# Ordering of the per-batch activation loads on the sync queue, in a hand-synchronised cross-attention and block-quantised FFN kernel

A Trainium2 kernel in raw Bass, reviewed for correctness before it was run.

## The reference

~~~python
import numpy as np
import jax
import jax.numpy as jnp
def _softmax(x, axis=-1):
    return jax.nn.softmax(x, axis=axis)
def _gelu(x):
    return jax.nn.gelu(x, approximate=True)
def _silu(x):
    return jax.nn.silu(x)
def _sigmoid(x):
    return jax.nn.sigmoid(x)
def _layernorm(x, axis=-1, eps=1e-05):
    m = jnp.mean(x, axis=axis, keepdims=True)
    v = jnp.var(x, axis=axis, keepdims=True)
    return (x - m) / jnp.sqrt(v + eps)
def _scatter_add(tgt, idx, src, axis=0):
    return tgt.at[idx].add(src)
def _segment_sum(src, seg, n):
    return jax.ops.segment_sum(src, seg, n)
kernel_name = 'mk_xattn_ffn_d1_seqx_r4_d18965'
def setup_inputs(seed: int=0):
    np.random.seed(seed)
    _w = jnp.asarray
    def _rec_inputs():
        import jax
        import jax.numpy as jnp
        _rk = jax.random.key(seed)
        x = 7.22e-05 + 1 * jax.random.normal(jax.random.fold_in(_rk, 1), (4, 512, 512), jnp.float32)
        _lenS = 512 - jax.random.randint(jax.random.fold_in(_rk, 7), (4,), 0, max(1, 512 // 4) + 1, jnp.int32)
        _lenS2 = 512 - jax.random.randint(jax.random.fold_in(_rk, 8), (4,), 0, max(1, 512 // 4) + 1, jnp.int32)
        _ctx_1024P = jax.random.normal(jax.random.fold_in(_rk, 11), (4, 16, 256), jnp.float32)
        _ctx_1024c = jax.random.dirichlet(jax.random.fold_in(_rk, 511), 0.3 * jnp.ones((16,), jnp.float32), (4, 512))
        _ctx_1024t = jnp.einsum('bsk,bkd->bsd', _ctx_1024c, _ctx_1024P)
        _ctx_1024t = _ctx_1024t * jax.lax.rsqrt(jnp.mean(jnp.square(_ctx_1024t)) + 1e-12) * 0.953939
        ctx_1024 = 2.81802e-05 + 1.00001 * (_ctx_1024t + 0.3 * jax.random.normal(jax.random.fold_in(_rk, 611), (4, 512, 256), jnp.float32))
        return (x, ctx_1024)
    x, ctx_1024 = _rec_inputs()
    def _L0_xattn_setup():
        import jax, jax.numpy as jnp
        import numpy as np
        key = jax.random.key(seed)
        ks = jax.random.split(key, 6)
        B, L, N, C, D = (8, 128, 512, 256, 128)
        return {'teacher_logits': jax.random.normal(ks[0], (B, L, N), dtype=jnp.float32), 'teacher_features': jax.random.normal(ks[1], (B, N, C), dtype=jnp.float32), 'Wq': jax.random.normal(ks[2], (D, C), dtype=jnp.float32) * (1.0 / np.sqrt(C)), 'bq': jnp.zeros((D,), dtype=jnp.float32), 'Wk': jax.random.normal(ks[3], (D, C), dtype=jnp.float32) * (1.0 / np.sqrt(C)), 'bk': jnp.zeros((D,), dtype=jnp.float32)}
    _L0_xattn_all = _L0_xattn_setup()
    _L0_xattn_in = {k: v for k, v in _L0_xattn_all.items() if k in ('Wq', 'bq', 'Wk', 'bk')}
    del _L0_xattn_all
    def _L0_ffn_setup():
        import jax, jax.numpy as jnp
        import numpy as np
        _FP8_MAX = 448.0
        _BLOCK = 32
        _EPS = 1e-30
        def _mx_dequant(t):
            rows, feat = t.shape
            blocks = t.reshape(rows, feat // _BLOCK, _BLOCK)
            max_abs = jnp.max(jnp.abs(blocks), axis=-1)
            scales = jnp.maximum(max_abs / _FP8_MAX, _EPS)
            q = (blocks / scales[..., None]).astype(jnp.float8_e4m3fn).astype(jnp.float32)
            return (q * scales[..., None]).reshape(rows, feat)
        def _mx_linear(x2d, w):
            return _mx_dequant(x2d) @ _mx_dequant(w).T
        key = jax.random.key(seed)
        k1, k2, k3, k4 = jax.random.split(key, 4)
        B, S, H, I = (2, 256, 512, 2048)
        return {'x': jax.random.normal(k1, (B, S, H), dtype=jnp.float32), 'gate_w': jax.random.normal(k2, (I, H), dtype=jnp.float32) * 0.02, 'up_w': jax.random.normal(k3, (I, H), dtype=jnp.float32) * 0.02, 'down_w': jax.random.normal(k4, (H, I), dtype=jnp.float32) * 0.02}
    _L0_ffn_all = _L0_ffn_setup()
    _L0_ffn_in = {k: v for k, v in _L0_ffn_all.items() if k in ('gate_w', 'up_w', 'down_w')}
    del _L0_ffn_all
    return {'x': x, 'ctx_1024': ctx_1024, 'L0_xattn_Wq': _L0_xattn_in['Wq'], 'L0_xattn_bq': _L0_xattn_in['bq'], 'L0_xattn_Wk': _L0_xattn_in['Wk'], 'L0_xattn_bk': _L0_xattn_in['bk'], 'L0_ffn_gate_w': _L0_ffn_in['gate_w'], 'L0_ffn_up_w': _L0_ffn_in['up_w'], 'L0_ffn_down_w': _L0_ffn_in['down_w']}
def reference(x, ctx_1024, L0_xattn_Wq, L0_xattn_bq, L0_xattn_Wk, L0_xattn_bk, L0_ffn_gate_w, L0_ffn_up_w, L0_ffn_down_w):
    import jax
    import jax.numpy as jnp
    def _L0_xattn_ref(teacher_logits, teacher_features, Wq, bq, Wk, bk):
        import jax, jax.numpy as jnp
        import numpy as np
        query = jnp.einsum('bnc,dc->bnd', teacher_features, Wq) + bq
        key = jnp.einsum('bnc,dc->bnd', teacher_features, Wk) + bk
        energy = jnp.einsum('bnd,bmd->bnm', query, key)
        attention = jax.nn.softmax(energy, axis=-1)
        x_m = jnp.einsum('bln,bmn->blm', teacher_logits, attention)
        return x_m
    def _L0_ffn_ref(x, gate_w, up_w, down_w):
        import jax, jax.numpy as jnp
        import numpy as np
        _FP8_MAX = 448.0
        _BLOCK = 32
        _EPS = 1e-30
        def _mx_dequant(t):
            rows, feat = t.shape
            blocks = t.reshape(rows, feat // _BLOCK, _BLOCK)
            max_abs = jnp.max(jnp.abs(blocks), axis=-1)
            scales = jnp.maximum(max_abs / _FP8_MAX, _EPS)
            q = (blocks / scales[..., None]).astype(jnp.float8_e4m3fn).astype(jnp.float32)
            return (q * scales[..., None]).reshape(rows, feat)
        def _mx_linear(x2d, w):
            return _mx_dequant(x2d) @ _mx_dequant(w).T
        B, S, H = x.shape
        x2d = x.reshape(B * S, H)
        gate = _mx_linear(x2d, gate_w)
        up = _mx_linear(x2d, up_w)
        h = jax.nn.silu(gate) * up
        out = _mx_linear(h, down_w)
        return out.reshape(B, S, H)
    x = x + _L0_xattn_ref(_layernorm(x, axis=-1), ctx_1024, L0_xattn_Wq, L0_xattn_bq, L0_xattn_Wk, L0_xattn_bk)
    x = x + _L0_ffn_ref(_layernorm(x, axis=-1), L0_ffn_gate_w, L0_ffn_up_w, L0_ffn_down_w)
    return x
_drawn_inputs = setup_inputs
def setup_inputs(seed=0):
    import zlib
    import numpy as np
    out = dict(_drawn_inputs(seed))
    spreads = {'L0_xattn_bq': (0.0, 0.1), 'L0_xattn_bk': (0.0, 0.1)}
    factors = {}
    for name, (base, spread) in spreads.items():
        noise = np.random.default_rng([zlib.crc32(name.encode()), seed]).standard_normal(out[name].shape)
        drawn = base * np.exp(spread * noise) if base else spread * noise
        out[name] = jnp.asarray(drawn.astype(out[name].dtype))
    for name, factor in factors.items():
        out[name] = (out[name] * factor).astype(out[name].dtype)
    return out
~~~

## The kernel before

This version failed with a semaphore race:

~~~text
SemaphoreRace: SP (I-89) increments semaphore 101:x_in from 16 to 32 and is not ordered after DVE (I-2412)'s wait for it >= 16, which can be met by SP (I-58) (incremented it to 16) and also by this update: on hardware the wait may pass after either.
~~~

~~~python
from contextlib import ExitStack
import concourse.bass as bass
from concourse import mybir
F32 = mybir.dt.float32
BF16 = mybir.dt.bfloat16
F16 = mybir.dt.float16
I32 = mybir.dt.int32
ALU = mybir.AluOpType
ACT = mybir.ActivationFunctionType
AX = mybir.AxisListType
P = 128
BLOCK = 32
FP8_MAX = 448.0
TINY = 1e-30
LN_EPS = 1e-5
MAGIC = float(2 ** 20)
MAGIC_FLOOR = 1.5 * 2 ** 14
EXPONENT_BITS = 0x7F800000
X_SCALE = float(2 ** 10)
ROOM = 64.0
STAGE1_STEPS = 26
SLOT_STEPS = 15
def xattn_ffn(nc, x, ctxT, wqT, bq, wkT, bk, gate_w, up_w, down_w, ident, out):
    B, L, H = x.shape
    C = ctxT.shape[1]
    I = gate_w.shape[0]
    LT = L // P
    HT = H // P
    CT = C // P
    IT = I // P
    CH = I // 512
    RT = B * LT
    UNIT = 2048
    GROUPS = UNIT // 512
    assert L == H == 512 and C % P == 0 and CH == B and HT == B and IT == 4 * GROUPS
    x_rows = x.rearrange("b (t p) h -> b p t h", p=P)
    out_rows = out.rearrange("b (t p) h -> (b t) p h", p=P)
    ctx_cols = ctxT.rearrange("b (t p) n -> b p t n", p=P)
    gate_rows = gate_w.rearrange("(c t p) h -> c p t h", p=P, t=4)
    up_rows = up_w.rearrange("(c t p) h -> c p t h", p=P, t=4)
    down_rows = down_w.rearrange("(c p) i -> c p i", p=P)
    with ExitStack() as stack:
        def sb(name, shape, dt):
            return stack.enter_context(nc.sbuf_tensor(name, shape, dt))
        def bank(name):
            return stack.enter_context(nc.psum_tensor(name, [P, 512], F32))
        def sem(name):
            return stack.enter_context(nc.semaphore(name))
        X = sb("X", [P, RT, H], F32)
        gu_hi = sb("gu_hi", [P, HT, 2, CH, 512], F16)
        gu_lo = sb("gu_lo", [P, HT, 2, CH, 512], F16)
        dn_hi = sb("dn_hi", [P, IT, H], F16)
        dn_lo = sb("dn_lo", [P, IT, H], F16)
        W = [sb(f"W{k}", [P, UNIT], F32) for k in range(3)]
        absW = sb("absW", [P, UNIT], BF16)
        AT = sb("AT", [P, HT, 512], F32)
        XT = sb("XT", [P, HT, 512], F32)
        probs = sb("probs", [P, LT, 512], F32)
        ctx_sb = sb("ctx_sb", [P, CT, 512], F32)
        qT = sb("qT", [P, 512], F32)
        kT = sb("kT", [P, 512], F32)
        xn = sb("xn", [P, 2, H], F32)
        wq_sb = sb("wq_sb", [P, CT, P], F32)
        wk_sb = sb("wk_sb", [P, CT, P], F32)
        bq_sb = sb("bq_sb", [P, 1], F32)
        bk_sb = sb("bk_sb", [P, 1], F32)
        idf = sb("idf", [P, P], F32)
        neg_id = sb("neg_id", [P, P], F16)
        NB = UNIT // BLOCK
        amax = sb("amax", [P, NB], F32)
        scale = sb("scale", [P, 3, NB], F32)
        rscale = sb("rscale", [P, NB], F32)
        dscale = sb("dscale", [P, NB], F32)
        smax = sb("smax", [P, 3], F32)
        umax = sb("umax", [P, 3], F32)
        pow2 = sb("pow2", [P, 1], F32)
        rpow2 = sb("rpow2", [P, 1], F32)
        unscale = sb("unscale", [P, 3, 4], F32)
        stats = sb("stats", [P, LT, 6], F32)
        mv = sb("mv", [P, LT, 2], F32)
        veps = sb("veps", [P, LT], F32)
        rstd = sb("rstd", [P, LT], F32)
        nmean = sb("nmean", [P, LT], F32)
        nmr = sb("nmr", [P, LT], F32)
        mhalf = sb("mhalf", [P, LT], F32)
        pool_idle = sb("pool_idle", [P, 1], F32)
        dve_idle = sb("dve_idle", [P, 1], F32)
        nmax = sb("nmax", [P, LT], F32)
        esum = sb("esum", [P, LT], F32)
        rsum = sb("rsum", [P, LT], F32)
        xstats = sb("xstats", [P, 6], F32)
        xmv = sb("xmv", [P, 2], F32)
        XB = H // BLOCK
        xamax = sb("xamax", [P, XB], F32)
        xscale = sb("xscale", [P, XB], F32)
        xrscale = sb("xrscale", [P, XB], F32)
        xdscale = sb("xdscale", [P, XB], F32)
        hpow2 = sb("hpow2", [P, 1], F32)
        odown = sb("odown", [P, 4], F32)
        h = W[0]
        hw = W[1]
        silu = probs
        hT_hi = AT[:, 0:2, :].bitcast(F16).rearrange("p a n -> p (a n)")
        hT_lo = AT[:, 2:4, :].bitcast(F16).rearrange("p a n -> p (a n)")
        xT_hi = XT[:, 0, :].bitcast(F16)[:, 0:512]
        xT_lo = XT[:, 0, :].bitcast(F16)[:, 512:1024]
        xw = XT[:, 1, :]
        absX = XT[:, 2, :].bitcast(BF16)[:, 0:512]
        G = [bank(f"G{i}") for i in range(4)]
        TB = [bank(f"TB{i}") for i in range(2)]
        AB = [bank(f"AB{i}") for i in range(2)]
        consts_in = sem("consts_in")
        x_in = sem("x_in")
        ctx_in = sem("ctx_in")
        w_in = [sem(f"w_in{k}") for k in range(3)]
        out_written = sem("out_written")
        dve_step = sem("dve_step")
        pool_step = sem("pool_step")
        const_ready = sem("const_ready")
        stats_ready = sem("stats_ready")
        rstd_ready = sem("rstd_ready")
        xn_ready = sem("xn_ready")
        att_ready = sem("att_ready")
        att_taken = sem("att_taken")
        energy_ready = sem("energy_ready")
        nmax_ready = sem("nmax_ready")
        exp_ready = sem("exp_ready")
        probs_ready = sem("probs_ready")
        xm_ready = sem("xm_ready")
        g_free = sem("g_free")
        smax_ready = sem("smax_ready")
        umax_ready = sem("umax_ready")
        wv_ready = sem("wv_ready")
        wabs_ready = sem("wabs_ready")
        wabs_used = sem("wabs_used")
        wd_ready = sem("wd_ready")
        turned = sem("turned")
        hi_ready = sem("hi_ready")
        rest_ready = sem("rest_ready")
        lo_ready = sem("lo_ready")
        xs_ready = sem("xs_ready")
        xr_ready = sem("xr_ready")
        xnorm_ready = sem("xnorm_ready")
        xv_ready = sem("xv_ready")
        xabs_ready = sem("xabs_ready")
        xd_ready = sem("xd_ready")
        x_turned = sem("x_turned")
        xhi_ready = sem("xhi_ready")
        xrest_ready = sem("xrest_ready")
        xlo_ready = sem("xlo_ready")
        gate_ready = sem("gate_ready")
        up_ready = sem("up_ready")
        silu_ready = sem("silu_ready")
        h_ready = sem("h_ready")
        hv_ready = sem("hv_ready")
        habs_ready = sem("habs_ready")
        hd_ready = sem("hd_ready")
        down_ready = sem("down_ready")
        down_taken = sem("down_taken")
        class Steps:
            def __init__(self, s):
                self.s, self.base, self.n, self.turn, self.each = s, 0, 0, 0, 0
            def done(self, instruction):
                instruction.then_inc(self.s, 1)
                self.n += 1
            @property
            def value(self):
                return self.turn * self.each + (self.base + self.n)
            def enter(self, turn, each):
                self.base, self.n, self.turn, self.each = self.base + self.n, 0, turn, each
            def leave(self, turns):
                assert self.n == self.each, (self.n, self.each)
                self.base, self.n, self.turn, self.each = self.base + turns * self.each, 0, 0, 0
        UNITS = 3 * B
        LAST = RT - 1
        def slots(eng, slot):
            slot(-1, gu=False, hidden=False, result=False)
            slot(0, hidden=False, result=False)
            slot(1, result=False)
            yield
            slot(LAST, rows=False)
            slot(LAST + 1, gu=False, rows=False)
            slot(LAST + 2, gu=False, rows=False, hidden=False)
        def unit_part(gu, dn, k, g, b):
            if k < 2:
                return gu[:, g, k, b, :]
            return dn[:, 4 * g:4 * g + 4, bass.ds(b * P, P)]
        block = stack.enter_context(nc.Block())
        @block.sync
        def _(sp):
            def loads(b, first):
                if not first:
                    sp.wait_ge(att_ready, 10 * b - 8)
                sp.dma_start(ctx_sb[:, :, :], ctx_cols[b]).then_inc(ctx_in, 16)
                sp.dma_start(X[:, bass.ds(b * LT, LT), :], x_rows[b]).then_inc(x_in, 16)
                for k, rows in enumerate((gate_rows, up_rows, down_rows)):
                    if not first:
                        sp.wait_ge(turned, 12 * b - 12 + 4 * k + 4)
                    dst = W[k][:, :] if k == 2 else W[k][:, :].rearrange("p (t n) -> p t n", n=H)
                    sp.dma_start(dst, rows[b]).then_inc(w_in[k], 16)
            for dst, src in ((wq_sb[:, :, :], wqT.rearrange("(t p) d -> p t d", p=P)),
                             (wk_sb[:, :, :], wkT.rearrange("(t p) d -> p t d", p=P)),
                             (bq_sb[:, :], bq), (bk_sb[:, :], bk), (idf[:, :], ident)):
                sp.dma_start(dst, src).then_inc(consts_in, 16)
            loads(0, True)
            with sp.Fori(1, B) as b:
                loads(b, False)
            with sp.Fori(0, RT) as r:
                sp.wait_ge(down_taken, r + 2)
                sp.dma_start(out_rows[r], X[:, r, :]).then_inc(out_written, 16)
            sp.wait_ge(out_written, 16 * RT)
        @block.gpsimd
        def _(pool):
            own = Steps(pool_step)
            def carry_wait():
                nc.gpsimd.tensor_tensor(pool_idle[:, :], mhalf[:, 0:1], mhalf[:, 0:1], ALU.mult)
            def inverse_std(m, n, ready):
                own.done(nc.gpsimd.tensor_scalar(veps[:, 0:n], m[:, :, 1], LN_EPS, 1.0, ALU.add, ALU.mult))
                own.done(nc.gpsimd.tensor_scalar(nmean[:, 0:n], m[:, :, 0], -1.0, 0.0, ALU.mult, ALU.add))
                pool.wait_ge(pool_step, own.value)
                own.done(nc.gpsimd.tensor_tensor(rstd[:, 0:n], veps[:, 0:n], mhalf[:, 0:n], ALU.pow))
                pool.wait_ge(pool_step, own.value)
                nc.gpsimd.tensor_tensor(nmr[:, 0:n], nmean[:, 0:n], rstd[:, 0:n], ALU.mult).then_inc(ready, 1)
            own.done(nc.gpsimd.memset(mhalf[:, :], -0.5))
            pool.wait_ge(pool_step, own.value)
            with pool.Fori(0, B) as b:
                own.enter(b, 3)
                pool.wait_ge(stats_ready, b + 1)
                carry_wait()
                inverse_std(mv, LT, rstd_ready)
                for k in range(3):
                    pool.wait_ge(smax_ready, 3 * b + (k + 1))
                    carry_wait()
                    nc.gpsimd.partition_all_reduce(umax[:, k:k + 1], smax[:, k:k + 1], P,
                                                   bass.bass_isa.ReduceOp.max).then_inc(umax_ready, 1)
                own.leave(B)
            with pool.Fori(0, RT) as r:
                own.enter(r, 3)
                pool.wait_ge(xs_ready, r + 1)
                carry_wait()
                inverse_std(xmv[:, :].unsqueeze(1), 1, xr_ready)
                own.leave(RT)
        @block.tensor
        def _(pe):
            def turn4(dst, tiles):
                for j, t in enumerate(tiles):
                    last = pe.matmul(dst[:, j * P:(j + 1) * P], t, idf[:, :], is_transpose=True,
                                     start=(j == 0), stop=(j == 3))
                return last
            def turn_group(n, tiles):
                which, count = n
                pe.wait_ge(lo_ready, count + 1)
                turn4(TB[which], tiles).then_inc(turned, 1)
            def subtract_hi(n, hi):
                which, count = n
                pe.wait_ge(hi_ready, count + 1)
                pe.matmul(TB[which][:, :], neg_id[:, :], hi, start=False, stop=True,
                          skip_group_check=True).then_inc(rest_ready, 1)
            pe.wait_ge(consts_in, 80)
            pe.wait_ge(const_ready, 1)
            with pe.Fori(0, B) as b:
                def att_bank(i):
                    pe.wait_ge(att_taken, 10 * b + (i + 1))
                    return AB[i % 2]
                pe.wait_ge(ctx_in, 16 * b + 16)
                for i, w in enumerate((wq_sb, wk_sb)):
                    dst = att_bank(i)
                    for t in range(CT):
                        last = pe.matmul(dst[:, :], w[:, t, :], ctx_sb[:, t, :], start=(t == 0), stop=(t == CT - 1))
                    last.then_inc(att_ready, 1)
                for lt in range(LT):
                    dst = att_bank(2 + lt)
                    pe.wait_ge(xn_ready, LT * b + (lt + 1))
                    turn4(dst, [xn[:, lt % 2, j * P:(j + 1) * P] for j in range(HT)]).then_inc(att_ready, 1)
                pe.wait_ge(att_taken, 10 * b + 4)
                for nt in range(LT):
                    pe.wait_ge(g_free, LT * b + (nt + 1))
                    pe.matmul(G[nt][:, :], qT[:, nt * P:(nt + 1) * P], kT[:, :],
                              start=True, stop=True).then_inc(energy_ready, 1)
                def turn_unit(k):
                    pe.wait_ge(wd_ready, 3 * b + (k + 1))
                    for pair in range(GROUPS // 2):
                        for g in (2 * pair, 2 * pair + 1):
                            if k < 2:
                                tiles = [W[k][:, t * H + g * P:t * H + (g + 1) * P] for t in range(4)]
                            else:
                                tiles = [W[k][:, (4 * g + t) * P:(4 * g + t + 1) * P] for t in range(4)]
                            turn_group((g % 2, 12 * b + (4 * k + g)), tiles)
                        for g in (2 * pair, 2 * pair + 1):
                            subtract_hi((g % 2, 12 * b + (4 * k + g)), unit_part(gu_hi, dn_hi, k, g, b))
                turn_unit(0)
                for nt in range(LT):
                    dst = att_bank(6 + nt)
                    pe.wait_ge(probs_ready, LT * b + (nt + 1))
                    turn4(dst, [probs[:, nt, j * P:(j + 1) * P] for j in range(HT)]).then_inc(att_ready, 1)
                pe.wait_ge(att_taken, 10 * b + 12)
                for lt in range(LT):
                    for j in range(HT):
                        last = pe.matmul(G[lt][:, :], XT[:, j, lt * P:(lt + 1) * P], AT[:, j, :],
                                         start=(j == 0), stop=(j == HT - 1))
                    last.then_inc(xm_ready, 1)
                turn_unit(1)
                turn_unit(2)
            N0 = 4 * UNITS
            def slot(r, gu=True, rows=True, hidden=True, result=True):
                def products(c):
                    if not (isinstance(r, int) and r == 0 and c < 2):
                        pe.wait_ge(h_ready, 4 * r + (c - 1))
                    for g, ready in ((0, gate_ready), (1, up_ready)):
                        dst = G[2 * (c % 2) + g]
                        n = 0
                        for j in range(HT):
                            for a, w in ((xT_hi, gu_hi), (xT_hi, gu_lo), (xT_lo, gu_hi)):
                                last = pe.matmul(dst[:, :], a[:, j * P:(j + 1) * P], w[:, j, g, c, :],
                                                 start=(n == 0), stop=(n == 3 * HT - 1))
                                n += 1
                        last.then_inc(ready, 1)
                def group(g):
                    return g % 2, 4 * r + (N0 - 4 + g)
                def turn(g):
                    turn_group(group(g), [hw[:, (4 * g + t) * P:(4 * g + t + 1) * P] for t in range(4)])
                def rest(g):
                    subtract_hi(group(g), hT_hi[:, g * 512:(g + 1) * 512])
                def down(g):
                    for part in range(2):
                        if part == 1:
                            pe.wait_ge(lo_ready, group(g)[1] + 3)
                        for j in range(4 * g, 4 * g + 4):
                            for a, w in ((((hT_hi, dn_hi), (hT_hi, dn_lo)), ((hT_lo, dn_hi),))[part]):
                                last = pe.matmul(AB[0][:, :], a[:, j * P:(j + 1) * P], w[:, j, :],
                                                 start=(g == 0 and part == 0 and j == 0 and w is dn_hi),
                                                 stop=(g == 3 and part == 1 and j == IT - 1))
                    return last
                if gu:
                    pe.wait_ge(xlo_ready, r + 1)
                    for c in range(3):
                        products(c)
                if hidden:
                    pe.wait_ge(hd_ready, r)
                    turn(0)
                    turn(1)
                if gu:
                    products(3)
                if hidden:
                    rest(0)
                    rest(1)
                if rows:
                    pe.wait_ge(xd_ready, r + 2)
                    turn4(AB[1], [xw[:, j * P:(j + 1) * P] for j in range(HT)]).then_inc(x_turned, 1)
                if hidden:
                    pe.wait_ge(down_taken, r)
                    down(0)
                    turn(2)
                    turn(3)
                if rows:
                    pe.wait_ge(xhi_ready, r + 2)
                    pe.matmul(AB[1][:, :], neg_id[:, :], xT_hi, start=False, stop=True,
                              skip_group_check=True).then_inc(xrest_ready, 1)
                if hidden:
                    down(1)
                    rest(2)
                    rest(3)
                    down(2)
                    down(3).then_inc(down_ready, 1)
            plan = slots(pe, slot)
            next(plan)
            with pe.Fori(2, LAST) as r:
                slot(r)
            next(plan, None)
        @block.scalar
        def _(act):
            def take(dst, src, ready, count, signal, **kw):
                act.wait_ge(ready, count)
                nc.scalar.activation(dst, src, kw.pop("func", ACT.Copy), **kw).then_inc(signal, 1)
            act.wait_ge(consts_in, 80)
            act.sem_inc(att_taken, 2)
            act.sem_inc(lo_ready, 2)
            with act.Fori(0, B) as b:
                act.wait_ge(rstd_ready, b + 1)
                act.wait_ge(x_in, 16 * b + 16)
                def normalize(lt):
                    nc.scalar.activation(xn[:, lt % 2, :], X[:, b * LT + lt, :], ACT.Identity,
                                         scale=rstd[:, lt:lt + 1], bias=nmr[:, lt:lt + 1]).then_inc(xn_ready, 1)
                def take_rows(lt):
                    take(XT[:, :, lt * P:(lt + 1) * P], AB[lt % 2][:, :].rearrange("p (j n) -> p j n", n=P),
                         att_ready, 10 * b + (lt + 3), att_taken)
                normalize(0)
                normalize(1)
                for dst, bias, i in ((qT, bq_sb, 0), (kT, bk_sb, 1)):
                    take(dst[:, :], AB[i][:, :], att_ready, 10 * b + (i + 1), att_taken,
                         func=ACT.Identity, bias=bias[:, 0:1])
                take_rows(0)
                take_rows(1)
                normalize(2)
                normalize(3)
                take_rows(2)
                take_rows(3)
                def unit_abs(k):
                    act.wait_ge(wabs_used, 3 * b + (k + 1))
                    act.wait_ge(wv_ready, 3 * b + (k + 1))
                    nc.scalar.activation(absW[:, :], W[k][:, :], ACT.Abs, scale=MAGIC).then_inc(wabs_ready, 1)
                def unit_split(k):
                    for pair in range(GROUPS // 2):
                        for what, ready, signal in (((gu_hi, dn_hi), turned, hi_ready), ((gu_lo, dn_lo), rest_ready, lo_ready)):
                            for g in (2 * pair, 2 * pair + 1):
                                src = TB[g % 2][:, :]
                                if k == 2:
                                    src = src.rearrange("p (j n) -> p j n", n=P)
                                take(unit_part(*what, k, g, b), src, ready, 12 * b + (4 * k + g + 1), signal)
                unit_abs(0)
                for nt in range(LT):
                    act.wait_ge(nmax_ready, LT * b + (nt + 1))
                    nc.scalar.activation(probs[:, nt, :], G[nt][:, :], ACT.Exp, bias=nmax[:, nt:nt + 1],
                                         accum_out=esum[:, nt:nt + 1]).then_inc(exp_ready, 1)
                unit_abs(1)
                unit_split(0)
                for nt in range(LT):
                    take(AT[:, :, nt * P:(nt + 1) * P], AB[nt % 2][:, :].rearrange("p (j n) -> p j n", n=P),
                         att_ready, 10 * b + (nt + 7), att_taken)
                unit_abs(2)
                unit_split(1)
                unit_split(2)
            N0 = 4 * UNITS
            def slot(r, gu=True, rows=True, hidden=True, result=True):
                def silu_of(c):
                    act.wait_ge(gate_ready, 4 * r + (c + 1))
                    nc.scalar.activation(silu[:, c % 2, :], G[2 * (c % 2)][:, :], ACT.Silu,
                                         scale=unscale[:, 0, c:c + 1]).then_inc(silu_ready, 1)
                def part(dst, g, ready, signal):
                    take(dst[:, g * 512:(g + 1) * 512], TB[g % 2][:, :], ready, 4 * r + (N0 - 3 + g), signal)
                if hidden:
                    act.wait_ge(hv_ready, r)
                    nc.scalar.activation(absW[:, :], hw[:, :], ACT.Abs, scale=MAGIC).then_inc(habs_ready, 1)
                if gu:
                    silu_of(0)
                    silu_of(1)
                if rows:
                    act.wait_ge(xr_ready, r + 2)
                    nc.scalar.activation(xn[:, 0, :], X[:, r + 1, :], ACT.Identity,
                                         scale=rstd[:, 0:1], bias=nmr[:, 0:1]).then_inc(xnorm_ready, 1)
                if gu:
                    silu_of(2)
                if hidden:
                    part(hT_hi, 0, turned, hi_ready)
                    part(hT_hi, 1, turned, hi_ready)
                if rows:
                    act.wait_ge(xv_ready, r + 2)
                    nc.scalar.activation(absX, xw, ACT.Abs, scale=MAGIC).then_inc(xabs_ready, 1)
                if gu:
                    silu_of(3)
                if hidden:
                    part(hT_lo, 0, rest_ready, lo_ready)
                    part(hT_lo, 1, rest_ready, lo_ready)
                if rows:
                    take(xT_hi, AB[1][:, :], x_turned, r + 2, xhi_ready)
                if hidden:
                    part(hT_hi, 2, turned, hi_ready)
                    part(hT_hi, 3, turned, hi_ready)
                if rows:
                    take(xT_lo, AB[1][:, :], xrest_ready, r + 2, xlo_ready)
                if hidden:
                    part(hT_lo, 2, rest_ready, lo_ready)
                    part(hT_lo, 3, rest_ready, lo_ready)
            plan = slots(act, slot)
            next(plan)
            with act.Fori(2, LAST) as r:
                slot(r)
            next(plan, None)
        @block.vector
        def _(dve):
            own = Steps(dve_step)
            def carry_wait():
                dve.tensor_copy(dve_idle[:, :], bq_sb[:, :])
            def then(instruction):
                own.done(instruction)
                dve.wait_ge(dve_step, own.value)
            def blocks(t):
                return t.rearrange("p (b k) -> p b k", k=BLOCK)
            def each_block(s):
                return s.unsqueeze(2).broadcast_to([P, s.shape[1], BLOCK])
            def block_scales(src, am, sc):
                then(dve.tensor_reduce(am, blocks(src), AX.X, ALU.max, apply_absolute_value=True))
                then(dve.tensor_scalar(sc, am, 1.0 / FP8_MAX, TINY, ALU.mult, ALU.max))
            def round_e4m3(v, av, last=None):
                then(dve.scalar_tensor_tensor(v, av, MAGIC_FLOOR, v, ALU.max, ALU.add))
                then(dve.scalar_tensor_tensor(v, av, MAGIC_FLOOR, v, ALU.max, ALU.subtract))
            def power_of_two(p2, rp2, largest):
                then(dve.tensor_scalar(p2.bitcast(I32), largest.bitcast(I32), EXPONENT_BITS, None, ALU.bitwise_and))
                then(dve.reciprocal(rp2, p2))
            dve.wait_ge(consts_in, 80)
            dve.tensor_scalar(neg_id[:, :], idf[:, :], -1.0, None, ALU.mult).then_inc(const_ready, 1)
            dve.sem_inc(g_free, LT)
            dve.sem_inc(wabs_used, 1)
            dve.sem_inc(down_taken, 1)
            with dve.Fori(0, B) as b:
                own.enter(b, STAGE1_STEPS)
                dve.wait_ge(x_in, 16 * b + 16)
                for lt in range(LT):
                    last = dve.bn_stats(stats[:, lt, :], X[:, b * LT + lt, :])
                then(last)
                carry_wait()
                for lt in range(LT):
                    last = dve.bn_aggr(mv[:, lt, :], stats[:, lt, :])
                last.then_inc(stats_ready, 1)
                def unit_scale(k):
                    dve.wait_ge(w_in[k], 16 * b + 16)
                    block_scales(W[k][:, :], amax[:, :], scale[:, k, :])
                    dve.tensor_reduce(smax[:, k:k + 1], scale[:, k, :], AX.X, ALU.max).then_inc(smax_ready, 1)
                    then(dve.reciprocal(rscale[:, :], scale[:, k, :]))
                    dve.tensor_tensor(blocks(W[k][:, :]), blocks(W[k][:, :]), each_block(rscale[:, :]),
                                      ALU.mult).then_inc(wv_ready, 1)
                def unit_round(k):
                    dve.wait_ge(umax_ready, 3 * b + (k + 1))
                    power_of_two(pow2[:, :], rpow2[:, :], umax[:, k:k + 1])
                    dve.tensor_scalar(unscale[:, k, bass.ds(b, 1)], pow2[:, :], 1.0 / ROOM,
                                      1.0 / X_SCALE if k < 2 else 1.0, ALU.mult, ALU.mult)
                    then(dve.tensor_scalar(dscale[:, :], scale[:, k, :], rpow2[:, 0:1], -ROOM, ALU.mult, ALU.mult))
                    dve.wait_ge(wv_ready, 3 * b + (k + 1))
                    dve.wait_ge(wabs_ready, 3 * b + (k + 1))
                    then(dve.scalar_tensor_tensor(W[k][:, :], absW[:, :], MAGIC_FLOOR, W[k][:, :], ALU.max, ALU.add))
                    dve.scalar_tensor_tensor(W[k][:, :], absW[:, :], MAGIC_FLOOR, W[k][:, :], ALU.max,
                                             ALU.subtract).then_inc(wabs_used, 1)
                    dve.wait_ge(wabs_used, 3 * b + (k + 2))
                    dve.tensor_tensor(blocks(W[k][:, :]), blocks(W[k][:, :]), each_block(dscale[:, :]),
                                      ALU.mult).then_inc(wd_ready, 1)
                unit_scale(0)
                for nt in range(LT):
                    dve.wait_ge(energy_ready, LT * b + (nt + 1))
                    dve.tensor_reduce(nmax[:, nt:nt + 1], G[nt][:, :], AX.X, ALU.max, negate=True).then_inc(nmax_ready, 1)
                unit_scale(1)
                unit_round(0)
                for nt in range(LT):
                    dve.wait_ge(exp_ready, LT * b + (nt + 1))
                    then(dve.reciprocal(rsum[:, nt:nt + 1], esum[:, nt:nt + 1]))
                    dve.tensor_scalar(probs[:, nt, :], probs[:, nt, :], rsum[:, nt:nt + 1], None,
                                      ALU.mult).then_inc(probs_ready, 1)
                unit_scale(2)
                unit_round(1)
                for lt in range(LT):
                    dve.wait_ge(xm_ready, LT * b + (lt + 1))
                    dve.tensor_tensor(X[:, b * LT + lt, :], X[:, b * LT + lt, :], G[lt][:, :],
                                      ALU.add).then_inc(g_free, 1)
                unit_round(2)
                own.leave(B)
            def slot(r, gu=True, rows=True, hidden=True, result=True):
                def hidden_of(c):
                    dve.wait_ge(silu_ready, 4 * r + (c + 1))
                    dve.wait_ge(up_ready, 4 * r + (c + 1))
                    dve.scalar_tensor_tensor(h[:, c * 512:(c + 1) * 512], G[2 * (c % 2) + 1][:, :],
                                             unscale[:, 1, c:c + 1], silu[:, c % 2, :],
                                             ALU.mult, ALU.mult).then_inc(h_ready, 1)
                if result:
                    dve.wait_ge(down_ready, r - 1)
                    for n in range(HT):
                        cols = slice(n * P, (n + 1) * P)
                        last = dve.scalar_tensor_tensor(X[:, r - 2, cols], AB[0][:, cols], odown[:, n:n + 1],
                                                        X[:, r - 2, cols], ALU.mult, ALU.add)
                    last.then_inc(down_taken, 1)
                if hidden:
                    then(dve.tensor_scalar(odown[:, :], unscale[:, 2, :], hpow2[:, 0:1], 1.0 / ROOM, ALU.mult, ALU.mult))
                    dve.wait_ge(habs_ready, r)
                    round_e4m3(hw[:, :], absW[:, :])
                    dve.tensor_tensor(blocks(hw[:, :]), blocks(hw[:, :]), each_block(dscale[:, :]),
                                      ALU.mult).then_inc(hd_ready, 1)
                if rows:
                    then(dve.bn_stats(xstats[:, :], X[:, r + 1, :]))
                    carry_wait()
                    dve.bn_aggr(xmv[:, :], xstats[:, :]).then_inc(xs_ready, 1)
                if gu:
                    hidden_of(0)
                    hidden_of(1)
                if rows:
                    dve.wait_ge(xnorm_ready, r + 2)
                    block_scales(xn[:, 0, :], xamax[:, :], xscale[:, :])
                    dve.tensor_scalar(xdscale[:, :], xscale[:, :], -X_SCALE, None, ALU.mult)
                    then(dve.reciprocal(xrscale[:, :], xscale[:, :]))
                    if not (isinstance(r, int) and r < 0):
                        dve.wait_ge(x_turned, r + 1)
                    dve.tensor_tensor(blocks(xw), blocks(xn[:, 0, :]), each_block(xrscale[:, :]),
                                      ALU.mult).then_inc(xv_ready, 1)
                if gu:
                    hidden_of(2)
                if rows:
                    dve.wait_ge(xabs_ready, r + 2)
                    round_e4m3(xw, absX)
                    dve.tensor_tensor(blocks(xw), blocks(xw), each_block(xdscale[:, :]), ALU.mult).then_inc(xd_ready, 1)
                if gu:
                    hidden_of(3)
                    dve.wait_ge(h_ready, 4 * r + 4)
                    block_scales(h[:, :], amax[:, :], scale[:, 0, :])
                    then(dve.tensor_reduce(smax[:, 0:1], scale[:, 0, :], AX.X, ALU.max))
                    power_of_two(hpow2[:, :], rpow2[:, :], smax[:, 0:1])
                    dve.tensor_scalar(dscale[:, :], scale[:, 0, :], rpow2[:, 0:1], -ROOM, ALU.mult, ALU.mult)
                    then(dve.reciprocal(rscale[:, :], scale[:, 0, :]))
                    if hidden:
                        dve.wait_ge(turned, 4 * r + 4 * UNITS)
                    dve.tensor_tensor(blocks(hw[:, :]), blocks(h[:, :]), each_block(rscale[:, :]),
                                      ALU.mult).then_inc(hv_ready, 1)
            plan = slots(dve, slot)
            next(plan)
            with dve.Fori(2, LAST) as r:
                own.enter(r - 2, SLOT_STEPS)
                slot(r)
                own.leave(LAST - 2)
            next(plan, None)
def kernel(x, ctx_1024, L0_xattn_Wq, L0_xattn_bq, L0_xattn_Wk, L0_xattn_bk, L0_ffn_gate_w, L0_ffn_up_w, L0_ffn_down_w):
    import numpy as np
    import concourse.bacc as bacc
    from concourse.bass_utils import run_bass_kernel_spmd
    arrays = {
        "x": np.ascontiguousarray(x),
        "ctxT": np.ascontiguousarray(np.transpose(ctx_1024, (0, 2, 1))),
        "wqT": np.ascontiguousarray(np.transpose(L0_xattn_Wq)),
        "bq": np.ascontiguousarray(np.reshape(L0_xattn_bq, (-1, 1))),
        "wkT": np.ascontiguousarray(np.transpose(L0_xattn_Wk)),
        "bk": np.ascontiguousarray(np.reshape(L0_xattn_bk, (-1, 1))),
        "gate_w": np.ascontiguousarray(L0_ffn_gate_w),
        "up_w": np.ascontiguousarray(L0_ffn_up_w),
        "down_w": np.ascontiguousarray(L0_ffn_down_w),
        "ident": np.eye(P, dtype=np.float32),
    }
    nc = bacc.Bacc("TRN2", target_bir_lowering=False, num_devices=1)
    args = [nc.dram_tensor(f"in_{n}", a.shape, mybir.dt.from_np(a.dtype), kind="ExternalInput").ap()
            for n, a in arrays.items()]
    out = nc.dram_tensor("out_y", arrays["x"].shape, F32, kind="ExternalOutput").ap()
    xattn_ffn(nc, *args, out)
    r = run_bass_kernel_spmd(nc, [{f"in_{n}": a for n, a in arrays.items()}], core_ids=[0])
    return r.results[0]["out_y"]
~~~

## The change

The sync engine streams context, activations and three weight units per batch, and all activation loads share the semaphore `x_in`. The change holds each later activation load until the layernorm statistics of the preceding batch have been signalled. Two activation loads are then never outstanding on `x_in` together, and the wait for one batch cannot be met by the load of the next. The remaining loads and all compute stay as they were.

~~~diff
--- before.py
+++ after.py
@@ -191,8 +191,10 @@
             def loads(b, first):
                 if not first:
                     sp.wait_ge(att_ready, 10 * b - 8)
                 sp.dma_start(ctx_sb[:, :, :], ctx_cols[b]).then_inc(ctx_in, 16)
+                if not first:
+                    sp.wait_ge(stats_ready, b)
                 sp.dma_start(X[:, bass.ds(b * LT, LT), :], x_rows[b]).then_inc(x_in, 16)
                 for k, rows in enumerate((gate_rows, up_rows, down_rows)):
                     if not first:
                         sp.wait_ge(turned, 12 * b - 12 + 4 * k + 4)
~~~

## The check

The check is the build for the chip, then a run in the instruction-level simulator with its race detector on. The run must end, and the outputs must be finite and agree with the reference within bounds. The ways it can end:

A. it passes
B. a data race: two accesses to the same memory (SBUF, PSUM or DRAM) that nothing orders, a PSUM bank conflict among them
C. a semaphore race: a wait that different increments can meet, or an increment or clear that is not ordered with a wait and can change what the wait sees
D. deadlock or hang: instructions wait on each other for ever, whether the build finds the cycle, the simulator stops, or the run times out
E. NaN or inf turns up in an output or on the way
F. wrong values: finite, but they differ from the reference by more than the check allows
G. a read of memory that was never written or still holds another tile's data, or an access out of bounds
H. the build refuses the kernel: no space, an operand or instruction that the hardware rules do not allow, or a check of the builder such as low-precision accumulation
I. the chip stops the program with an error

## The review, before the run

**`x_in`, the changed semaphore.** Loads raise it to 16, 32, 48 and 64. DVE and ACT both wait for `16 * b + 16`. Previously the load of batch 1 needed only `att_ready >= 2`, the q and k projections, which say nothing about X. Two loads could be in flight on one semaphore, the hazard the Trainium skill's DMA page describes.

Now SP waits `stats_ready >= b`. DVE raises `stats_ready` to b with the `bn_aggr` of batch b-1, after its own wait `x_in >= 16b`. The chain is load b-1 landed, DVE wait, `stats_ready`, SP wait, load b issued. The reported DVE pair is ordered.

**ACT's wait on `x_in` deserves the least trust.** Nothing orders ACT's wait before SP issues the next load. `att_ready >= 2` goes back only to ACT's initial `sem_inc(att_taken, 2)`, and `stats_ready` comes from DVE. A detector that wants every later increment ordered after every earlier wait would name ACT next.

Two facts argue against a real ambiguity:
- Load b+1 is issued only after load b has landed, so the second increment is ordered after the first. Passing on either one implies that the first has arrived.
- ACT waits `rstd_ready >= b+1` first. That comes from Pool after `stats_ready`, so ACT is already ordered behind load b when it reaches `x_in`.

The kernel also lets single-engine producers run ahead of waits. PE can raise `att_ready` from 2 to 3 with no ordering after SP's wait for 2. Ordered increments must be tolerated for that to be legal.

**`stats_ready`, new second waiter.** DVE's step from 1 to 2 needs `x_in >= 32`, hence the load SP issues after its own wait. Pool's wait precedes the `umax_ready` that DVE needs in the same batch. Both are ordered.

**Deadlock from the new wait.** Statistics of batch b-1 need DVE to finish batch b-2 and load X of b-1. Both depend only on `loads(b-1)` and earlier. There is no cycle.

**Other DMA semaphores.**
- `ctx_in`: PE is the only waiter. The reload follows `10b-8`, which is 10(b-1)+2, both projections of the previous batch.
- `w_in[k]`: DVE is the only waiter. The reload follows `turned >= 12b-12+4k+4`, after the last PE read of `W[k]`.
- `consts_in` (80) and `out_written` (256) are waited on only at their totals.

**Step counts.** DVE stage 1 is 1+9+12+4 = 26. A full slot is 3+6+6 = 15. Pool does 3 per turn. All match.

**PSUM.** Eight one-bank tensors fill PSUM.
- `AB`: writing i needs take i-2, which is `att_taken >= 10b+i+1` with the initial 2.
- `TB`: group n needs `lo_ready >= n+1`. Stage 2 continues at 48.
- `G`: stage 1 uses `g_free`. Stage 2 uses `h_ready >= 4r+c-1`, and row 0 is covered through `xlo_ready`.
- `AB[0]`: `down_taken >= r` holds back the next down product until the earlier result is read.
- The fp32 transposes write the bank before `subtract_hi` accumulates with `start=False`, which fits the skill's PSUM page on written bits.

**SBUF reuse.**
- `xn`, `XT`, `AT` and `probs` are rewritten only after PE signals that follow the earlier reads.
- `hw` is held by `turned >= 4r+48`, and `absW` by `wabs_used` or DVE order before `hv_ready`.
- X rows are distinct per batch, so the moved load overwrites nothing live.
- The output DMA of row r waits `down_taken >= r+2`, which that row's result reaches.

**Stage 2 progress.** The PE, ACT and DVE slot orders were followed through one full slot and the ragged ends -1, 0, 1, 15, 16 and 17. Each wait is met by earlier work.

**Numerics.** Adding 2^20·|v| leaves an fp32 step of 2^(e-3), three mantissa bits. The floor 1.5·2^14 gives the subnormal step 2^-9. Scaled weights stay below 2·448·64 = 57344, inside fp16. The negation in the second rounding step is cancelled by `-ROOM` and `-X_SCALE`. Reciprocal instead of division may flip rare rounding ties.

**Build.** The only addition is one register-valued wait, a form already used in the same loop.

The real hazard is closed. What remains is how strictly the detector treats ACT's redundant wait.

Chances: A 57%, B 4%, C 30%, D 2%, E 1%, F 4%, G 1%, H 1%, I 0%.

Forecast: A

## The result

The version failed with a data race.

~~~text
RaceCondition: Single-core race (core 0)
WRITE(pool_idle) without proper synchronization with prior op WRITE(pool_idle) which is Pool instruction #12, but this WRITE is only synchronized with Pool instructions through #11.
Prior Instruction I-155 :  PL TensorTensor wait:S[smax_ready]>=R[Pool_tmp_152] out=[dt.float32@pool_idle_set:[[1, 128], [1, 1]]] in=[dt.float32@mhalf_set:[[4, 128], [1, 1]], dt.float32@mhalf_set:[[4, 128], [1, 1]]] op=AluOpType.mult 
Current Instruction I-160 :  PL TensorTensor wait:S[smax_ready]>=R[Pool_tmp_157] out=[dt.float32@pool_idle_set:[[1, 128], [1, 1]]] in=[dt.float32@mhalf_set:[[4, 128], [1, 1]], dt.float32@mhalf_set:[[4, 128], [1, 1]]] op=AluOpType.mult 
~~~

## The repair

A later version passed the same check. Against the failing version:

~~~diff
--- before.py
+++ after.py
@@ -83,7 +83,7 @@
         nmean = sb("nmean", [P, LT], F32)
         nmr = sb("nmr", [P, LT], F32)
         mhalf = sb("mhalf", [P, LT], F32)
-        pool_idle = sb("pool_idle", [P, 1], F32)
+        pool_idle = sb("pool_idle", [P, 4], F32)
         dve_idle = sb("dve_idle", [P, 1], F32)
         nmax = sb("nmax", [P, LT], F32)
         esum = sb("esum", [P, LT], F32)
@@ -214,8 +214,8 @@
         @block.gpsimd
         def _(pool):
             own = Steps(pool_step)
-            def carry_wait():
-                nc.gpsimd.tensor_tensor(pool_idle[:, :], mhalf[:, 0:1], mhalf[:, 0:1], ALU.mult)
+            def carry_wait(n):
+                nc.gpsimd.tensor_tensor(pool_idle[:, n:n + 1], mhalf[:, 0:1], mhalf[:, 0:1], ALU.mult)
             def inverse_std(m, n, ready):
                 own.done(nc.gpsimd.tensor_scalar(veps[:, 0:n], m[:, :, 1], LN_EPS, 1.0, ALU.add, ALU.mult))
                 own.done(nc.gpsimd.tensor_scalar(nmean[:, 0:n], m[:, :, 0], -1.0, 0.0, ALU.mult, ALU.add))
@@ -228,18 +228,18 @@
             with pool.Fori(0, B) as b:
                 own.enter(b, 3)
                 pool.wait_ge(stats_ready, b + 1)
-                carry_wait()
+                carry_wait(0)
                 inverse_std(mv, LT, rstd_ready)
                 for k in range(3):
                     pool.wait_ge(smax_ready, 3 * b + (k + 1))
-                    carry_wait()
+                    carry_wait(1 + k)
                     nc.gpsimd.partition_all_reduce(umax[:, k:k + 1], smax[:, k:k + 1], P,
                                                    bass.bass_isa.ReduceOp.max).then_inc(umax_ready, 1)
                 own.leave(B)
             with pool.Fori(0, RT) as r:
                 own.enter(r, 3)
                 pool.wait_ge(xs_ready, r + 1)
-                carry_wait()
+                carry_wait(0)
                 inverse_std(xmv[:, :].unsqueeze(1), 1, xr_ready)
                 own.leave(RT)
         @block.tensor
@@ -559,9 +559,11 @@
                                                         X[:, r - 2, cols], ALU.mult, ALU.add)
                     last.then_inc(down_taken, 1)
                 if hidden:
-                    then(dve.tensor_scalar(odown[:, :], unscale[:, 2, :], hpow2[:, 0:1], 1.0 / ROOM, ALU.mult, ALU.mult))
                     dve.wait_ge(habs_ready, r)
                     round_e4m3(hw[:, :], absW[:, :])
+                    if result:
+                        dve.wait_ge(down_taken, r)
+                    then(dve.tensor_scalar(odown[:, :], unscale[:, 2, :], hpow2[:, 0:1], 1.0 / ROOM, ALU.mult, ALU.mult))
                     dve.tensor_tensor(blocks(hw[:, :]), blocks(hw[:, :]), each_block(dscale[:, :]),
                                       ALU.mult).then_inc(hd_ready, 1)
                 if rows:
~~~

## Which parts matter

Each of these was run through the same check:

- only the part of the repair at lines 86 to 86 (from `pool_idle = sb("pool_idle", [P, 1], F32)`) of the failing version: was refused by the build ("AssertionError: tensor_tensor free size mismatch: AP[0] has 4 elements per partition, AP[1] has 1 elements per partition /   line 628, in kernel: xattn_ffn(nc, *args, out) /   line 214, in xattn_ffn: @block.gpsimd")
- only the part of the repair at lines 562 to 565 (from `then(dve.tensor_scalar(odown[:, :], unscale[:, 2, :], hpow2[:, 0:1], 1`) of the failing version: failed with a data race, as before
- the repair without its part at lines 86 to 86 (from `pool_idle = sb("pool_idle", [P, 1], F32)`) of the failing version: was refused by the build ("IndexError: slice (Some(1), Some(2), None) for dimension 1 is out of range [0, 1] for [128, 1] /   line 630, in kernel: xattn_ffn(nc, *args, out) /   line 214, in xattn_ffn: @block.gpsimd")
- the repair without its part at lines 562 to 565 (from `then(dve.tensor_scalar(odown[:, :], unscale[:, 2, :], hpow2[:, 0:1], 1`) of the failing version: failed with a data race ("RaceCondition: Single-core race (core 0) / WRITE(odown) without proper synchronization with prior op READ(odown) which is DVE instruction #307, but this WRITE is only synchronized with DVE instructions through #305. / Prior Instruction I-2151 : DVE TensorScalarPtr out=[dt.float32@X_set:R[DVE_tmp_2149][[8192, 128], [1, 128]]] in=[dt.float32@AB0_set:[[512, 128], [1, 128]], dt.float32@odown_set:[[4, 128], [1, 1]], dt.float32@X_set:R[DVE_tmp_2149][[8192, 128], [1, 128]]] op0=AluOpType.mult reverse0=False op1=AluOpType.add reverse1=False apply_transpose=False")

## Why

**The fault.** On Pool, `carry_wait()` runs `nc.gpsimd.tensor_tensor(pool_idle[:, :], mhalf[:, 0:1], mhalf[:, 0:1], ALU.mult)`. Every call writes the same one-column tile. The call has no `own.done` and no `then_inc`, so no semaphore reports its completion directly.

Within a batch, the loop `for k in range(3):` calls it three times, each time after `pool.wait_ge(smax_ready, 3 * b + (k + 1))`. The `partition_all_reduce` that follows raises `umax_ready`, but Pool never waits on `umax_ready`. A later call is therefore ordered after an earlier one only as far as DVE's `smax_ready` implies Pool progress.

**How far that reaches:**
- Before call k=1, DVE has waited for `energy_ready`. That follows `xn_ready` and so `rstd_ready`, which Pool raises on the `nmr` product. The next Pool compute instruction is the k=0 call itself, so the order stops one short of it.
- Before call k=2, DVE has run `unit_round(0)`, which waits for `umax_ready >= 3b+1`. That covers the k=0 reduce. The next Pool compute instruction is the k=1 call, again one short.

This is the shape of the message: the prior write is "Pool instruction #12, but this WRITE is only synchronized with Pool instructions through #11". Both instructions carry a wait on `smax_ready`. The message does not say which of the two pairs, or which trip, it names.

The other repeats are ordered:
- The first call of a batch and the k=0 call are separated by the `pool_step` waits inside `inverse_std`.
- The k=2 call and the next batch's first call are separated by `unit_round(2)`, which waits for the third reduce before DVE signals new statistics.

**The changed lines.** The new `sp.wait_ge(stats_ready, b)` plays no part. The Pool lines are the same in both versions. The earlier version stopped at the semaphore race, and this one gets past it to the next defect. The passing version keeps the wait, so the check accepts the remaining waits on `x_in`, ACT's included.

**The repair, first part.** `pool_idle` becomes `[P, 4]`, and `carry_wait(n)` writes column n: 0 for the statistics calls and `1 + k` for the three others. Neighbouring writes no longer overlap. A column is next written a loop trip later, after DVE has waited for that batch's `umax_ready`, or, for column 0, after the `pool_step` waits.

No wait is added. The overlap is removed, and the Pool instructions stay as unordered as before. Since nothing reads `pool_idle`, that is enough. Widening the tile alone, or changing the calls without widening it, was refused by the build, so those lines belong together.

**The repair, second part.** This removes a different race that was already in the failing version. In `slot`, four `scalar_tensor_tensor` instructions read `odown`. The next instruction overwrites `odown` with no wait on them.

The repair moves the overwrite below `round_e4m3` and puts `dve.wait_ge(down_taken, r)` before it when `result` holds. `down_taken` starts at 1 and gains one per result. Row 0's result is in slot 2, so the count is r once slot r's four reads are done. This adds a real order.

With only this part, the run failed with a data race as before. Without it, the run got past `pool_idle` and failed on `WRITE(odown)`. Both parts are needed to pass, but the reported failure belongs to the first.

**Not settled.** No run shows the first part replaced by a wait on `umax_ready` before the next call. That would order the writes as well (not run).

## On a chip

For `pool_idle` only the checker objects: both writes store -0.5 times -0.5, nothing reads the tile, and by the Trainium skill's page "GPSIMD Engine Reference" each core takes the same partitions of every instruction and finishes its share before the next. Whether the `odown` overwrite could overtake its readers on a chip is not settled by anything shown.

## The review in hindsight

The review gave B 4% and put its doubt on `x_in`, where the check raised no objection.

The step that went wrong is the list under "SBUF reuse", which covers `xn`, `XT`, `AT`, `probs`, `hw`, `absW` and X. `pool_idle` and `odown` appear nowhere, and both were unordered. The list names a few data buffers, so neither the scratch tile that nobody reads nor the small operand tile `odown` was checked there for a repeated write.

"Step counts" says "Pool does 3 per turn. All match." That sum was right, but it leaves out `carry_wait`, which is called without `own.done`. Asking which Pool wait covers a Pool instruction that no step counts would have led to the three calls in `for k in range(3):`. They share one column, and no Pool wait on `pool_step` or `umax_ready` stands between them.

For `odown`, the line "`down_taken >= r` holds back the next down product until the earlier result is read" protects `AB[0]` through PE. DVE's own overwrite comes straight after `last.then_inc(down_taken, 1)` with no wait.

The reading of the change itself held: the ordering through `stats_ready` survives in the passing version.

## What to carry to other kernels

When a change clears one reported race, the next run may report another, so check the whole kernel and not just the changed lines. List every tile each engine writes, dummy tiles included, and for each pair of overlapping touches on Pool, ACT or DVE of which at least one is a write name the wait or drain that covers the earlier one. A compute instruction without its own semaphore increment has no wait that names it directly, so look for a wait on a later compute instruction of the same engine. On Pool, ACT or DVE the checker counts write after write even where nothing reads the result, and write after read on a single engine.
